# A change to a kernel

A Trainium2 kernel in raw Bass. Each change is traced through the code before it is run; then its result is given, and at the end why.

## The inputs

From the reference program:

~~~python
kernel_name = 'mk_prb_d1_jaxref_r8_52eec8'
~~~

The reference program's inputs, by name, type and shape:

~~~text
L0_attn_x: float32 [8, 1024, 128]
L0_attn_W_qkv: float32 [128, 384]
L0_attn_W_o: float32 [128, 128]
L0_ffn_centroids: float32 [8, 128]
L0_ffn_ln_g: float32 [8, 128]
L0_ffn_ln_b: float32 [8, 128]
L0_ffn_w1: float32 [8, 512, 128]
L0_ffn_b1: float32 [8, 512]
L0_ffn_w2: float32 [8, 128, 512]
L0_ffn_b2: float32 [8, 128]
~~~

## The kernel

This version passes the check below. Parts that the changes do not touch are left out, as marked.

~~~python
import concourse.bass as bass
from concourse import mybir
from contextlib import ExitStack
F32, BF16 = mybir.dt.float32, mybir.dt.bfloat16
I32, U32 = mybir.dt.int32, mybir.dt.uint32
ALU = mybir.AluOpType
ACT = mybir.ActivationFunctionType
AX = mybir.AxisListType.X
def reach(eng, sem, value):
    if value > 0:
        eng.wait_ge(sem, value)
def moe_attention_kernel(nc, x, w_qkv, w_o, centroids, ln_g, ln_b, w1, b1, w2, b2, out):
    B, L, D = x.shape
    E, F, _ = w1.shape
    P = 128
    H = 16
    DK = D // H
    NCH = L // P
    NT = B * NCH
    NTOK = B * L
    HALF = B // 2
    NQ = NT // HALF
    G = 4
    J = H // G
    FC = F // P
    NS = NT + E - 1
    ROW = D + 4
    RING = 8
    ROUNDS = (NS + RING - 1) // RING
    DEEP = 16
    EPS = 1e-5
    BATCH = G * HALF
    NB = NT // BATCH
    CH = 64
    NC = P // CH
    PAIRS = J // 2
    LATE = 9
    RT = 72
    assert RT >= NTOK // P + 1
    PAIR = 2
    NH = NT // PAIR
    ROUTED = LATE * HALF // PAIR
    STEPS = [(0, 0, B // 2), (0, B // 2, B)] + [(c, 0, B) for c in range(1, NCH)]
    RAW = 3
    x_v = x.rearrange("b (c p) d -> p c b d", p=P)
    slots_d = nc.dram_tensor("slots_d", ((E * RT + 1) * P, ROW), F32, kind="Internal").ap()
# ... lines 47 to 50 left out
    with ctx:
        def sb(name, shape, dt=F32):
            return ctx.enter_context(nc.sbuf_tensor(name, shape, dt))
        def sem(name):
            return ctx.enter_context(nc.semaphore(name))
        S = {}
        def s(name):
            if name not in S:
                S[name] = sem(name)
            return S[name]
        def bcast(v, axis, n):
            shape = list(v.shape)
            return v.unsqueeze(axis).to_broadcast(shape[:axis] + [n] + shape[axis:])
        WE = F + FC * D
# ... lines 65 to 69 left out
        wts = xT[:, :, :].rearrange("p t k -> p (t k)")
        wqkv = sb("wqkv", [P, 3 * D])
        wo = sb("wo", [P, D])
        ident = sb("ident", [P, P])
        causal = sb("causal", [P, CH])
        headmask = sb("headmask", [P, P])
        gmask = sb("gmask", [P, J * DK])
        eps = sb("eps", [P, 1])
        junk = sb("junk", [P, 1])
        small = sb("small", [E * FC + 3 * E, D])
        NSM = E * FC + 3 * E
        smallT = sb("smallT", [P, 2 * 32])
        b1T = sb("b1T", [P, E * FC])
        cenT = smallT[:, E * FC:E * FC + 32]
        gT = smallT[:, E * FC + E:E * FC + 2 * E]
        b2b = sb("b2b", [P, E, D])
        lbb = sb("lbb", [P, E, D])
        stats = sb("stats", [P, 2, B, 6])
        mv = sb("mv", [P, NT, 2])
        std = sb("std", [P, 2, B])
        rstd = sb("rstd", [P, NT])
        nmr = sb("nmr", [P, NT])
        qx = sb("qx", [P, 2, HALF, J, P])
        qT = sb("qT", [P, 2, HALF * P])
        kT = sb("kT", [P, 2, HALF * P])
        kn = sb("kn", [P, 2, HALF * D])
        sq = sb("sq", [P, HALF * D])
        kvar = sb("kvar", [P, HALF * H])
        kstd = sb("kstd", [P, HALF * H])
# ... lines 99 to 101 left out
        TW = NC * PAIRS * CH
        pr = sb("pr", [P, 2, G, PAIR * TW])
        y = sb("y", [P, 2, HALF * P])
        SW = J * DK
        GW = 64
# ... lines 107 to 111 left out
        w1raw = sb("w1raw", [P, RAW, FC, D])
# ... lines 113 to 123 left out
        notbefore = sb("notbefore", [P, P], BF16)
        onesb = sb("onesb", [P, P], BF16)
        desc = sb("desc", [P, E])
        iot_i = sb("iot_i", [P, NS], I32)
        iotk = sb("iotk", [P, NS])
        cnt = sb("cnt", [P, 2, E])
        cnt_i = sb("cnt_i", [P, E], I32)
        before = sb("before", [P, E, E])
        ahead = sb("ahead", [P, E, E])
        base = sb("base", [P, E], BF16)
        tail0_i = sb("tail0_i", [P, E], I32)
        tail_i = sb("tail_i", [P, E], I32)
        fold = sb("fold", [P, FC])
        id_i = sb("id_i", [P, NT], I32)
        tmp_nt = sb("tmp_nt", [P, NT])
        tmp_nt2 = sb("tmp_nt2", [P, NT])
        top = sb("top", [P, NT])
        pos_i = sb("pos_i", [P, NT], I32)
        eid_i = sb("eid_i", [P, NS + RING], I32)
        place = sb("place", [P, NS + 1])
        place_i = sb("place_i", [P, NS + 1], I32)
        xs = rows[:, 0:DEEP, :]
        empty = sb("empty", [P, ROW])
        xss = wide[:, 0:2 * D].rearrange("p (a d) -> p a d", a=2)
        xsT = wide[:, 2 * D:4 * D].rearrange("p (a d) -> p a d", a=2)
# ... lines 149 to 153 left out
        BANK = 512
        sc = ctx.enter_context(nc.psum_tensor("sc", [P, G * BANK], F32))
        SC = [sc[:, g * BANK:(g + 1) * BANK] for g in range(G)]
        banks = [ctx.enter_context(nc.psum_tensor(f"bank{i}", [P, BANK], F32)) for i in range(4)]
        FA, FB, Y = banks[0], banks[1], banks[2:4]
        RANK = HALF * GW
        def own_columns(up, par, c):
            v = vz[CH * up:CH * (up + 1), par, c, 0, 0, 0, 2 * DK * up:2 * DK * up + DK]
            return bass.AP(tensor=vz, offset=v.offset,
                           ap=[[2 * NC * HALF * G * PAIRS * SW, CH], [PAIRS * SW, HALF * G], [SW + DK, PAIRS], [1, DK]])
        def values_of(up, c):
            return vp[CH * c:CH * (c + 1), :].rearrange("p (q j d) -> p q j d", j=J, d=DK)[:, :, 2 * up:2 * up + 2, :]
        def by_act(h):
            return 1 if h < ROUTED else 0
        def inner(k):
            return SC[2 + k % 2] if k else FA
        def out_early(n):
            return n % 2 == 1 and n < 9
        block = ctx.enter_context(nc.Block())
        def expert_registers(eng):
            return [eng.alloc_register(f"expert{j}") for j in range(RING + 4)]
        def load_experts(eng, regs, i):
            eng.load(regs, eid_i[0:1, RING * i:RING * i + RING + 4])
            return [eng.snap(r, min_val=0, max_val=E - 1) for r in regs]
        @block.sync
        def _(sp):
            def load_tokens(c):
                if c == 2:
                    sp.wait_ge(s("lnx_act"), 2)
                if c > 2:
                    sp.wait_ge(s("lnx_act"), c)
                    sp.wait_ge(s("lnx_pool"), 2 * (c - 2))
                if c >= 2:
                    sp.wait_ge(s("lnx_dve"), c)
                sp.dma_start(xin[:, c % 2, :, :], x_v[:, c, :, :]).then_inc(s(f"x_in{c + 1}"), 16)
            def load_resid(n):
                half = n % 2
                reach(sp, s(f"attn_out{half}"), 16 * (n // 2))
                sp.dma_start(res[:, half, :, :], x_v[:, n // 2, half * HALF:(half + 1) * HALF, :])\
                  .then_inc(s(f"resid_in{half}"), 16)
            def load_expert(e):
                reach(sp, s("w1_ps"), e - RAW + 1)
                reach(sp, s("w2_ps"), e - RAW + 1)
                reach(sp, s("b1_fold"), e - RAW + 1)
                sp.dma_start(w1raw[:, e % RAW, :, :], w1.rearrange("e (c p) d -> p e c d", p=P)[:, e, :, :])\
                  .then_inc(s(f"w_in{e % RAW}"), 16)
                sp.dma_start(w2raw[:, e % RAW, :], w2.rearrange("e d f -> d e f")[:, e, :])\
                  .then_inc(s(f"w_in{e % RAW}"), 16)
            def fill_tails():
                sp.wait_ge(s("zero_ready"), 2)
                sp.dma_start(slots_d[E * RT * P:(E * RT + 1) * P, :], empty[:, :]).then_inc(s("tails"), 16)
                sp.wait_ge(s("tail_ready"), 1)
                regs = [sp.alloc_register(f"tail{e}") for e in range(E)]
                sp.load(regs, tail_i[0:1, 0:E])
                for e in range(E):
                    row = sp.snap(regs[e], min_val=0, max_val=((E - 1) * RT + RT - 1) * P)
                    sp.dma_start(slots_d[bass.ds(row, P), :], empty[:, :]).then_inc(s("tails"), 16)
            for st, (c, lo, hi) in enumerate(STEPS[:2]):
                sp.dma_start(xin[:, c, lo:hi, :], x_v[:, c, lo:hi, :]).then_inc(s(f"x_in{st}"), 16)
            sp.dma_start(wqkv[:, :], w_qkv).then_inc(s("wqkv_in"), 16)
            sp.dma_start(small[0:E * FC, :], b1.rearrange("e (c p) -> (e c) p", p=P)).then_inc(s("small_in"), 16)
            sp.dma_start(small[E * FC:E * FC + E, :], centroids).then_inc(s("small_in"), 16)
            sp.dma_start(small[E * FC + E:E * FC + 2 * E, :], ln_g).then_inc(s("small_in"), 16)
            sp.dma_start(small[E * FC + 2 * E:NSM, :], ln_b).then_inc(s("small_in"), 16)
            load_tokens(1)
            sp.dma_start(wo[:, :], w_o).then_inc(s("wo_in"), 16)
            load_resid(0)
            load_resid(1)
            load_tokens(2)
            def store_quad(n):
                c, half = n // 2, n % 2
                sp.wait_ge(s("res_ready"), n + 1)
                sp.dma_start(out_v[:, c, half * HALF:(half + 1) * HALF, :], res[:, half, :, :])\
                  .then_inc(s(f"attn_out{half}"), 16)
            for n in range(NQ - 1):
                if n + 3 < NCH:
                    load_tokens(n + 3)
                if n:
                    store_quad(n - 1)
                    load_resid(n + 1)
                if n == 2:
                    sp.dma_start(lbb[:, :, :], ln_b.partition_broadcast(P)).then_inc(s("lb_in"), 16)
                if n == 4:
                    sp.dma_start(b2b[:, :, :], b2.partition_broadcast(P)).then_inc(s("b2_in"), 16)
                if 3 <= n < 3 + RAW:
                    load_expert(n - 3)
                if n >= 9 and n - 9 + RAW < E:
                    load_expert(n - 9 + RAW)
                if n == LATE + 1:
                    fill_tails()
            tiles = [sp.alloc_register(f"tile{j}") for j in range(RING)]
            def load_slots(i):
                last = min(RING, NS - RING * i)
                sp.load(tiles[0:last], place_i[0:1, RING * i:RING * i + last])
                for j in range(last):
                    k = RING * i + j
                    a = k % DEEP
                    tile = sp.snap(tiles[j], min_val=0, max_val=E * RT)
                    reach(sp, s(f"out_done{a}"), 16 * (k // DEEP))
                    sp.dma_start(xs[:, a, :], slots_v[:, bass.ds(tile, 1), :]).then_inc(s(f"se_in{a}"), 16)
            sp.wait_ge(s("eid_ready"), 1)
            sp.wait_ge(s("tails"), 16 * (E + 1))
# ... lines 256 to 265 left out
        def _(pool):
# ... lines 267 to 298 left out
            def ln_norm(st, tiles):
                c = STEPS[st][0]
                pool.wait_ge(s("rstd_ready"), st + 1)
                for b in tiles:
                    t = c * B + b
                    last = pool.tensor_scalar(rows[:, t, 0:D], xin[:, c % 2, b, :], mv[:, t, 0:1], rstd[:, t:t + 1],
                                              ALU.subtract, ALU.mult)
                last.then_inc(s("lnx_pool"), 1)
            def values_own(n):
                pool.wait_ge(s("v_sb"), n + 1)
                reach(pool, s("av_ps"), 2 * (n - 1))
                if n == 0:
                    pool.wait_ge(s("vz_zero0"), NC)
                reach(pool, s("pr_even"), min(2 * n, ROUTED))
                for a in range(2):
                    reach(pool, s(f"scattered{a}"), 16 * ((sent[0] + 1 - a) // 2))
                pool.tensor_copy(own_columns(0, n % 2, 0), values_of(0, 0))
                pool.tensor_copy(own_columns(1, n % 2, 1), values_of(1, 1)).then_inc(s("vz_own"), 1)
                pool.wait_ge(s("vz_own"), n + 1)
            def mask_scores(h):
                pool.wait_ge(s("se_sb"), h + 1)
                pv = pr[:, h % 2, 0, :].rearrange("p (j t) -> p j t", t=CH)
                pool.tensor_tensor(pv, pv, bcast(causal[:, :], 1, PAIR * TW // CH), ALU.mult).then_inc(s("pr_even"), 1)
            def send_rows(count):
                for t in range(sent[0], min(NT, sent[0] + count)):
                    if t % BATCH == 0:
                        pool.wait_ge(s("route_done"), t // BATCH + 1)
                        pool.wait_ge(s("rows_done"), t // BATCH + 1)
                    pool.indirect_dma_start(slots_d, bass.IndirectOffsetOnAxis(ap=pos_i[:, t:t + 1], axis=0),
                                            rows[:, t, :], None, bounds_check=E * RT * P - 1, oob_is_err=False)\
                        .then_inc(s(f"scattered{t % 2}"), 16)
                    sent[0] = t + 1
            def state_middle(n):
                half = n % 2
                pool.wait_ge(s("dsta_sb"), n + 1)
                reach(pool, s("inter_ps"), n)
                if n < 2:
                    pool.tensor_copy(smid[:, :, :], dstate[:, 0, :, :]).then_inc(s("smid_ready"), 1)
                else:
                    pool.tensor_tensor(smid[:, :, :], state[:, half * HALF:(half + 1) * HALF, :], dstate[:, 0, :, :],
                                       ALU.add).then_inc(s("smid_ready"), 1)
            def state_end(n):
                half = n % 2
                pool.wait_ge(s("dstb_sb"), n + 1)
                pool.wait_ge(s("smid_ready"), n + 1)
                reach(pool, s("intera_ps"), n - 1)
                pool.tensor_tensor(state[:, half * HALF:(half + 1) * HALF, :], smid[:, :, :], dstate[:, 1, :, :],
                                   ALU.add).then_inc(s("state_ready"), 1)
# ... lines 347 to 388 left out
            def scatter_out(k):
                a = k % DEEP
                pool.wait_ge(s("ye_ready"), k + 1)
                pool.indirect_dma_start(out_rows,
                                        bass.IndirectOffsetOnAxis(ap=xs[:, a, D + 2:D + 3].bitcast(U32), axis=0),
                                        ye[:, a, :], None, bounds_check=NTOK - 1, oob_is_err=False,
                                        compute_op=ALU.add).then_inc(s(f"out_done{a}"), 16)
            for k in range(NS):
                scatter_out(k)
        @block.scalar
        def _(act):
            def ln_root(st):
                c, lo, hi = STEPS[st]
                act.wait_ge(s("mv_ready"), st + 1)
                if c >= 2:
                    act.wait_ge(s("rstd_ready"), c)
                nc.scalar.activation(std[:, c % 2, lo:hi], mv[:, c * B + lo:c * B + hi, 1], ACT.Sqrt, bias=eps[:, 0:1])\
                    .then_inc(s("std_ready"), 1)
            def ln_norm(st, tiles):
                c = STEPS[st][0]
                act.wait_ge(s("nmr_ready"), st + 1)
                for b in tiles:
                    t = c * B + b
                    last = nc.scalar.activation(rows[:, t, 0:D], xin[:, c % 2, b, :], ACT.Identity, bias=nmr[:, t:t + 1],
                                                scale=rstd[:, t:t + 1])
                last.then_inc(s("lnx_act"), 1)
            def xT_copy(u, bank):
                act.wait_ge(s("xT_ps"), u + 1)
                nc.scalar.activation(xT[:, HALF * u:HALF * (u + 1), :],
                                     bank[:, :].rearrange("p (i t) -> p i t", t=P), ACT.Copy).then_inc(s("xT_sb"), 1)
            def affT_copy(b):
                act.wait_ge(s("affT_ps"), b + 1)
                reach(act, s("aff_ps"), b)
                nc.scalar.activation(affT[:, :], Y[0][:, :], ACT.Copy).then_inc(s("affT_sb"), 1)
            def q_expand(n, j):
                if j == 0:
                    act.wait_ge(s("q_ps"), n + 1)
                    reach(act, s("sc_ps"), 2 * (n - 1))
                ins = nc.scalar.activation(qx[:, n % 2, :, j, :], FA[:, :].rearrange("p (i t) -> p i t", t=P), ACT.Copy,
                                           scale=gmask[:, j * DK:j * DK + 1])
                if j == J - 1:
                    ins.then_inc(s("qx_sb"), 1)
            def q_copy(n):
                reach(act, s("inter_ps"), n - 1)
                nc.scalar.activation(qT[:, n % 2, :], FA[:, :], ACT.Copy).then_inc(s("qT_sb"), 1)
            def k_square(n):
                act.wait_ge(s("kn_sb"), n + 1)
                reach(act, s("kvar_ready"), n)
                nc.scalar.activation(sq[:, :], kn[:, n % 2, :], ACT.Square).then_inc(s("sq_ready"), 1)
            def k_root(n):
                act.wait_ge(s("kvar_ready"), n + 1)
                reach(act, s("krs_ready"), n)
                nc.scalar.activation(kstd[:, :], kvar[:, :], ACT.Sqrt, scale=1.0 / DK, bias=eps[:, 0:1])\
                    .then_inc(s("kstd_ready"), 1)
            def second_root(b):
                act.wait_ge(s("var2_ready"), b + 1)
                tiles = slice(b * BATCH, (b + 1) * BATCH)
                nc.scalar.activation(tmp_nt2[:, tiles], tmp_nt[:, tiles], ACT.Sqrt, bias=eps[:, 0:1])\
                    .then_inc(s("std2_ready"), 1)
            def score_copy(h):
                act.wait_ge(s("sc_ps"), h + 1)
                reach(act, s("av_ps"), h - 1)
                nc.scalar.activation(pr[:, h % 2, 0, :], SC[0], ACT.Copy).then_inc(s("se_sb"), 1)
            def values_own(n):
                act.wait_ge(s("v_sb"), n + 1)
                reach(act, s("av_ps"), 2 * (n - 1))
                nc.scalar.activation(own_columns(0, n % 2, 0), values_of(0, 0), ACT.Copy)
                nc.scalar.activation(own_columns(1, n % 2, 1), values_of(1, 1), ACT.Copy).then_inc(s("vz_own"), 1)
            def values_across(n):
                act.wait_ge(s("v_sb"), n + 1)
                if n < 2:
                    act.wait_ge(s(f"vz_zero{n}"), NC)
                reach(act, s("av_ps"), 2 * (n - 1))
                nc.scalar.activation(own_columns(0, n % 2, 1), values_of(0, 1), ACT.Copy)
                nc.scalar.activation(own_columns(1, n % 2, 0), values_of(1, 0), ACT.Copy).then_inc(s("vz_across"), 1)
            def small_copy():
                act.wait_ge(s("small_ps"), 1)
                nc.scalar.activation(smallT[:, 0:NSM], Y[1][:, 0:NSM], ACT.Copy).then_inc(s("small_sb"), 1)
            def kT_copy(n):
                act.wait_ge(s("kT_ps"), n + 1)
                reach(act, s("sc_ps"), 2 * (n - 1))
                nc.scalar.activation(kT[:, n % 2, :], FB[:, :], ACT.Copy).then_inc(s("kT_sb"), 1)
            def kn_copy(n):
                act.wait_ge(s("kn_ps"), n + 1)
                reach(act, s("ds_ps"), n - 1)
                nc.scalar.activation(kn[:, n % 2, :], FB[:, :], ACT.Copy).then_inc(s("kn_sb"), 1)
            def y_copy(n):
                act.wait_ge(s("av_ps"), 2 * n + 2)
                reach(act, s("out_ps"), n - 1)
                nc.scalar.activation(y[:, n % 2, :], Y[n % 2][:, :], ACT.Copy).then_inc(s("y_sb"), 1)
            def w1_copy(e):
                act.wait_ge(s("w1_ps"), e + 1)
                nc.scalar.activation(wts[:, WE * e:WE * e + F], FA[:, :], ACT.Copy, scale=gT[:, e:e + 1])\
                    .then_inc(s("w1_sb"), 1)
            def w2_copy(e):
                act.wait_ge(s("w2_ps"), e + 1)
                act.wait_ge(s("v_ps"), 2 * e + 2)
                nc.scalar.activation(wts[:, WE * e + F:WE * (e + 1)], FB[:, :], ACT.Copy).then_inc(s("w2_sb"), 1)
            act.wait_ge(s("eps_ready"), 1)
            nc.scalar.activation(junk[:, :], eps[:, :], ACT.Sqrt)
            ln_root(0)
            ln_norm(0, (0, 1))
            ln_root(1)
            xT_copy(0, SC[0])
            ln_norm(1, (4, 5))
            act.wait_ge(s("masks_ready"), 1)
# ... lines 495 to 534 left out
                    if more:
                        values_across(n + 1)
                    if norm:
                        xT_copy(2 * n + 2, FA)
                        xT_copy(2 * n + 3, FB)
                    elif n - 7 < E:
                        w1_copy(n - 7)
                        w2_copy(n - 7)
                    if more and n + 1 >= LATE:
                        values_own(n + 1)
                    if n == 0:
                        small_copy()
            def se_xT(k):
                act.wait_ge(s("sex_ps"), k + 1)
                reach(act, s("h_ps"), k - 1)
                nc.scalar.activation(xsT[:, k % 2, :], SC[k % 2][:, 0:P], ACT.Copy).then_inc(s("sex_sb"), 1)
            def se_xT_first():
                act.wait_ge(s("sex_ps"), 2)
                nc.scalar.activation(xsT[:, :, :], FB[:, 0:2 * P].rearrange("p (a t) -> p a t", t=P), ACT.Copy)\
                    .then_inc(s("sex_sb"), 2)
            def se_relu(k, e):
                act.wait_ge(s("h_ps"), k + 1)
                reach(act, s("d_ps"), k - 1)
                for c in range(FC):
                    last = nc.scalar.activation(ht[:, k % 2, c * P:(c + 1) * P], inner(k)[:, c * P:(c + 1) * P],
                                                ACT.Relu, bias=b1T[:, bass.ds(e * FC + c, 1)])
                last.then_inc(s("ht_sb"), 1)
            def se_gates(i):
                last = min(RING, NS - RING * i)
                for j in range(last):
                    k = RING * i + j
                    act.wait_ge(s(f"se_in{k % DEEP}"), 16 * (k // DEEP + 1))
                a = RING * i % DEEP
                nc.scalar.activation(xs[:, a:a + last, D + 1], xs[:, a:a + last, D + 1], ACT.Sigmoid)\
                    .then_inc(s("gates"), 1)
            act.wait_ge(s("eid_ready"), 1)
            regs = expert_registers(act)
            e = load_experts(act, regs, 0)
            act.wait_ge(s("b1_fold"), E)
            nc.scalar.activation(junk[:, :], eps[:, :], ACT.Sigmoid)
            y_copy(NQ - 1)
            se_xT_first()
            se_relu(0, e[2])
            se_gates(0)
            for i in range(ROUNDS):
                if i:
                    e = load_experts(act, regs, i)
                for a in range(min(RING, NS - RING * i)):
                    k = RING * i + a
                    if k:
                        se_relu(k, e[a + 2])
                    if k + 2 < NS:
                        se_xT(k + 2)
                    if a == RING // 2 and i + 1 < ROUNDS:
                        se_gates(i + 1)
        @block.vector
        def _(dve):
            chain = [0]
            def link(ins):
                chain[0] += 1
                ins.then_inc(s("dve_chain"), 1)
                dve.wait_ge(s("dve_chain"), chain[0])
            nc.vector.memset(eps[:, :], EPS).then_inc(s("eps_ready"), 1)
            nc.vector.memset(onesb[:, :], 1.0)
            for e in range(E):
# ... lines 600 to 602 left out
            for e in range(E):
                nc.vector.memset(desc[:, e:e + 1], float(E - e))
                nc.vector.memset(before[:, e, e:E], 0.0)
                if e:
                    nc.vector.memset(before[:, e, 0:e], 1.0)
            nc.vector.memset(smallT[:, NSM:2 * 32], 0.0).then_inc(s("small_sb"), 1)
            nc.vector.memset(rows[:, :, D + 3], 0.0)
            for c in range(NC):
                nc.vector.memset(vz[:, 0, c, :, :, :, :], 0.0).then_inc(s("vz_zero0"), 1)
            def ln_stats(st, tiles):
                c, lo, hi = STEPS[st]
                dve.wait_ge(s(f"x_in{st}"), 16)
                for b in tiles:
                    last = nc.vector.bn_stats(stats[:, c % 2, b, :], xin[:, c % 2, b, :])
                if tiles[-1] == hi - 1:
                    last.then_inc(s("stats_done"), 1)
            def ln_moments(st):
                c, lo, hi = STEPS[st]
                dve.wait_ge(s("stats_done"), st + 1)
                for b in range(lo, hi):
                    last = nc.vector.bn_aggr(mv[:, c * B + b, :], stats[:, c % 2, b, :])
                last.then_inc(s("mv_ready"), 1)
            def ln_inverse(st):
                c, lo, hi = STEPS[st]
                dve.wait_ge(s("std_ready"), st + 1)
                nc.vector.reciprocal(rstd[:, c * B + lo:c * B + hi], std[:, c % 2, lo:hi]).then_inc(s("rstd_ready"), 1)
                dve.wait_ge(s("rstd_ready"), st + 1)
            def ln_shift(st):
                c, lo, hi = STEPS[st]
                nc.vector.scalar_tensor_tensor(out=nmr[:, c * B + lo:c * B + hi], in0=mv[:, c * B + lo:c * B + hi, 0],
                                               scalar=-1.0, in1=rstd[:, c * B + lo:c * B + hi], op0=ALU.mult,
                                               op1=ALU.mult).then_inc(s("nmr_ready"), 1)
            def ln_norm(st, tiles):
                c = STEPS[st][0]
                for b in tiles:
                    t = c * B + b
                    last = nc.vector.tensor_scalar(rows[:, t, 0:D], xin[:, c % 2, b, :], mv[:, t, 0:1], rstd[:, t:t + 1],
                                                   ALU.subtract, ALU.mult)
                last.then_inc(s("lnx_dve"), 1)
# ... lines 642 to 644 left out
            nc.vector.tensor_reduce(out=gmask[:, :], in_=headmask[:, :].rearrange("p (g k) -> p k g", g=G), axis=AX,
                                    op=ALU.add).then_inc(s("masks_ready"), 1)
            ln_inverse(0)
            ln_shift(0)
# ... lines 649 to 661 left out
            def kT_copy(n):
                dve.wait_ge(s("kT_ps"), n + 1)
                reach(dve, s("sc_ps"), 2 * (n - 1))
                nc.vector.tensor_copy(kT[:, n % 2, :], FB[:, :]).then_inc(s("kT_sb"), 1)
            def kn_copy(n):
                dve.wait_ge(s("kn_ps"), n + 1)
                reach(dve, s("ds_ps"), n - 1)
                nc.vector.tensor_copy(kn[:, n % 2, :], FB[:, :]).then_inc(s("kn_sb"), 1)
            def k_var(n):
                dve.wait_ge(s("sq_ready"), n + 1)
                nc.vector.tensor_reduce(out=kvar[:, :], in_=sq[:, :].rearrange("p (h d) -> p h d", d=DK), axis=AX,
                                        op=ALU.add).then_inc(s("kvar_ready"), 1)
            def k_rstd(n):
                dve.wait_ge(s("kstd_ready"), n + 1)
                nc.vector.reciprocal(krs[:, :], kstd[:, :]).then_inc(s("krs_ready"), 1)
            def v_scale(n, bank):
                dve.wait_ge(s("v_ps"), n + 1)
                dve.wait_ge(s("krs_ready"), n + 1)
                reach(dve, s("ds_ps"), n)
                reach(dve, s("vz_own"), n)
                reach(dve, s("vz_across"), n)
                nc.vector.tensor_tensor(vp[:, :].rearrange("p (q d) -> p q d", d=DK),
                                        bank[:, :].rearrange("p (q d) -> p q d", d=DK), bcast(krs[:, :], 2, DK),
                                        ALU.mult).then_inc(s("v_sb"), 1)
            def score_mask(h):
                dve.wait_ge(s("sc_ps"), h + 1)
                reach(dve, s("av_ps"), h - 1)
                a = by_act(h)
                for b in range(PAIR if h == NH - 1 else 1):
                    w = slice(b * TW, (b + 1) * TW) if h == NH - 1 else slice(0, PAIR * TW)
                    j = (w.stop - w.start) // CH
                    nc.vector.tensor_tensor(pr[:, h % 2, a:G, w].rearrange("p g (j t) -> p g j t", t=CH),
                                            sc[:, a * BANK:G * BANK].rearrange("p (g w) -> p g w", w=BANK)[:, :, w]
                                            .rearrange("p g (j t) -> p g j t", t=CH),
                                            bcast(bcast(causal[:, :], 1, j), 1, G - a), ALU.mult).then_inc(s("so_sb"), 1)
            def dstate_first(n):
                dve.wait_ge(s("ds_ps"), n + 1)
                reach(dve, s("smid_ready"), n)
                nc.vector.tensor_tensor(dstate[:, 0, :, :], Y[n % 2][:, 0:HALF * GW].rearrange("p (i k) -> p i k", k=GW),
                                        bcast(smask[:, :], 1, HALF), ALU.mult).then_inc(s("dsta_sb"), 1)
            def dstate_second(n):
                reach(dve, s("state_ready"), n)
                nc.vector.tensor_tensor(dstate[:, 1, :, :], FA[:, 0:HALF * GW].rearrange("p (i k) -> p i k", k=GW),
                                        bcast(smask[:, :], 1, HALF), ALU.mult).then_inc(s("dstb_sb"), 1)
            def state_steps(n):
                st = state[:, (n % 2) * HALF:(n % 2 + 1) * HALF, :]
                dve.wait_ge(s("dsta_sb"), n + 1)
                reach(dve, s("inter_ps"), n)
                nc.vector.tensor_tensor(smid[:, :, :], st, dstate[:, 0, :, :], ALU.add).then_inc(s("smid_ready"), 1)
                if n < NQ - 2:
                    dve.wait_ge(s("smid_ready"), n + 1)
                    dve.wait_ge(s("dstb_sb"), n + 1)
                    reach(dve, s("intera_ps"), n - 1)
                    nc.vector.tensor_tensor(st, smid[:, :, :], dstate[:, 1, :, :], ALU.add).then_inc(s("state_ready"), 1)
            def result(n):
                half = n % 2
                dve.wait_ge(s("out_ps"), n + 1)
                dve.wait_ge(s(f"resid_in{half}"), 16 * (n // 2 + 1))
                nc.vector.tensor_tensor(res[:, half, :, :], Y[n % 2][:, :].rearrange("p (i d) -> p i d", d=D),
                                        res[:, half, :, :], ALU.add).then_inc(s("res_ready"), 1)
            def b1_fold(e):
                dve.wait_ge(s("w1_ps"), e + 1)
                dve.wait_ge(s("lb_in"), 16)
                for c in range(FC):
                    last = nc.vector.scalar_tensor_tensor(out=w1raw[:, e % RAW, c, :], in0=w1raw[:, e % RAW, c, :], scalar=1.0,
                                                          in1=lbb[:, e, :], op0=ALU.mult, op1=ALU.mult,
                                                          accum_out=fold[:, c:c + 1])
                link(last)
                nc.vector.tensor_tensor(b1T[:, e * FC:(e + 1) * FC], smallT[:, e * FC:(e + 1) * FC], fold[:, :],
                                        ALU.add).then_inc(s("b1_fold"), 1)
            def over_e(v):
                return bcast(v, 2, E)
            def over_t(v, n=NT):
                return bcast(v, 1, n)
            def aff_copy(b):
                dve.wait_ge(s("aff_ps"), b + 1)
                nc.vector.tensor_copy(aff[:, b * BATCH:(b + 1) * BATCH, :].rearrange("p (g i) e -> p i g e", g=G),
                                      Y[0][:, :].rearrange("p (i g r) -> p i g r", i=HALF, g=G)[:, :, :, 0:E])\
                    .then_inc(s("aff_sb"), 1)
            def choose(b):
                tiles = slice(b * BATCH, (b + 1) * BATCH)
                dve.wait_ge(s("aff_sb"), b + 1)
                link(nc.vector.tensor_reduce(out=rows[:, tiles, D + 1], in_=aff[:, tiles, :], axis=AX, op=ALU.max))
                link(nc.vector.tensor_tensor(rt1[:, :, :], aff[:, tiles, :], over_e(rows[:, tiles, D + 1]), ALU.is_ge))
                link(nc.vector.tensor_tensor(rt1[:, :, :], rt1[:, :, :], over_t(desc[:, :], BATCH), ALU.mult))
                link(nc.vector.tensor_reduce(out=top[:, tiles], in_=rt1[:, :, :], axis=AX, op=ALU.max))
                link(nc.vector.tensor_tensor(ohb[:, tiles, :], rt1[:, :, :], over_e(top[:, tiles]), ALU.is_equal))
# ... lines 749 to 768 left out
            def second_norm(b):
                tiles = slice(b * BATCH, (b + 1) * BATCH)
                link(nc.vector.tensor_tensor(tmp_nt[:, tiles], rstd[:, tiles], rstd[:, tiles], ALU.mult))
                nc.vector.tensor_tensor(tmp_nt[:, tiles], tmp_nt[:, tiles], mv[:, tiles, 1], ALU.mult)\
                    .then_inc(s("var2_ready"), 1)
            def second_rstd(b):
                tiles = slice(b * BATCH, (b + 1) * BATCH)
                dve.wait_ge(s("std2_ready"), b + 1)
                nc.vector.reciprocal(rows[:, tiles, D], tmp_nt2[:, tiles]).then_inc(s("rows_done"), 1)
            def ranks(b):
                dve.wait_ge(s("rank_ps"), b + 1)
                if b == NB - 1:
                    link(nc.vector.tensor_scalar(cnt_i[:, :], FA[:, RANK + BATCH * E:RANK + BATCH * E + E], float(P - 1), None, ALU.add))
                nc.vector.tensor_tensor(rank[:, :, :], FA[:, RANK:RANK + BATCH * E].rearrange("p (t e) -> p t e", e=E),
                                        ohb[:, b * BATCH:(b + 1) * BATCH, :], ALU.mult).then_inc(s("rank_sb"), 1)
            def places(b):
                tiles = slice(b * BATCH, (b + 1) * BATCH)
                dve.wait_ge(s("rank_sb"), b + 1)
                link(nc.vector.tensor_reduce(out=top[:, tiles], in_=rank[:, :, :], axis=AX, op=ALU.add))
                nc.vector.tensor_copy(pos_i[:, tiles], top[:, tiles]).then_inc(s("route_done"), 1)
            def tiles_of_experts():
                nc.vector.scalar_tensor_tensor(out=tail_i[:, :], in0=cnt_i[:, :], scalar=float(1 - P), in1=tail0_i[:, :],
                                               op0=ALU.add, op1=ALU.add).then_inc(s("tail_ready"), 1)
                dve.wait_ge(s("tail_ready"), 1)
                link(nc.vector.tensor_scalar(cnt_i[:, :], cnt_i[:, :], 7, None, ALU.arith_shift_right))
                link(nc.vector.tensor_copy(cnt[:, 0, :], cnt_i[:, :]))
                link(nc.vector.tensor_tensor(ahead[:, :, :], over_t(cnt[:, 0, :], E), before[:, :, :], ALU.mult))
                link(nc.vector.tensor_reduce(out=cnt[:, 1, :], in_=ahead[:, :, :], axis=AX, op=ALU.add))
                link(nc.vector.tensor_tensor(cnt[:, 1, :], cnt[:, 0, :], cnt[:, 1, :], ALU.add))
            def slots_begun():
                link(nc.vector.tensor_scalar(cnt[:, 0, :], cnt[:, 0, :], -1.0, float(RT), ALU.mult, ALU.add))
                link(nc.vector.tensor_tensor(eidf, over_t(cnt[:, 1, :], NS), bcast(iotk[:, :], 2, E), ALU.is_le))
            def experts_of_slots():
                link(nc.vector.tensor_reduce(out=place[:, 0:NS], in_=eidf, axis=AX, op=ALU.add))
                link(nc.vector.tensor_scalar(eid_i[:, 2:NS + 2], place[:, 0:NS], float(E - 1), None, ALU.min))
            def places_of_slots():
                link(nc.vector.tensor_tensor(eidf, eidf, over_t(cnt[:, 0, :], NS), ALU.mult))
            def slots_placed():
                link(nc.vector.tensor_reduce(out=place[:, 0:NS], in_=eidf, axis=AX, op=ALU.add))
                link(nc.vector.tensor_tensor(place[:, 0:NS], place[:, 0:NS], iotk[:, :], ALU.add))
                nc.vector.tensor_scalar(place_i[:, 0:NS], place[:, 0:NS], float(E * RT), None, ALU.min)\
                    .then_inc(s("eid_ready"), 1)
            def se_scale(k):
                a = k % DEEP
                dve.wait_ge(s(f"se_in{a}"), 16 * (k // DEEP + 1))
                reach(dve, s("sex_ps"), k - 1)
                nc.vector.tensor_scalar(xss[:, k % 2, :], xs[:, a, 0:D], xs[:, a, D:D + 1], None, ALU.mult)\
                    .then_inc(s("xss_ready"), 1)
            def se_weights(k, e):
                reach(dve, s("d_ps"), k - 2)
                nc.vector.tensor_copy(ws[:, k % 3, :], wts[:, bass.ds(e * WE, WE)]).then_inc(s("ws_ready"), 1)
            def se_shift(k, e):
                a = k % DEEP
                reach(dve, s("ye_ready"), k - 1)
                dve.wait_ge(s("gates"), k // RING + 1)
                nc.vector.scalar_tensor_tensor(out=yb[:, k % 2, :], in0=b2b[:, e, :], scalar=xs[:, a, D + 1:D + 2],
                                               in1=xs[:, a, 0:D], op0=ALU.mult, op1=ALU.add).then_inc(s("yb_ready"), 1)
            def se_result(k):
                a = k % DEEP
                reach(dve, s(f"out_done{a}"), 16 * (k // DEEP))
                dve.wait_ge(s("yb_ready"), k + 1)
                dve.wait_ge(s("d_ps"), k + 1)
                nc.vector.scalar_tensor_tensor(out=ye[:, a, :], in0=banks[k % 2][:, 0:D],
                                               scalar=xs[:, a, D + 1:D + 2], in1=yb[:, k % 2, :], op0=ALU.mult,
                                               op1=ALU.add).then_inc(s("ye_ready"), 1)
            kT_copy(0)
            ln_stats(2, range(4))
# ... lines 836 to 839 left out
            k_rstd(0)
            v_scale(0, Y[1])
            nc.vector.tensor_scalar(notbefore[:, :], ones_v[:, :], 1.0, None, ALU.subtract)
            nc.vector.tensor_copy(iotk[:, :], iot_i[:, :])
            nc.vector.tensor_copy(rows[:, :, D + 2].bitcast(I32), id_i[:, :])
            for h in range(NH):
                n = h // 2
                more = n + 1 < NQ
                norm = n + 1 < NCH
                stat = n + 2 < NCH
                if h % 2 == 0:
                    if n == NQ - 1:
                        b1_fold(E - 1)
                        dstate_first(n)
                        score_mask(h)
                    else:
                        score_mask(h)
                        dstate_first(n)
                    if n < NQ - 2:
                        dstate_second(n)
                    if n in (3, 5, 7, 9):
                        ranks(n // 2 - 1)
                    if n >= LATE:
                        state_steps(n)
                    if norm:
# ... lines 865 to 874 left out
                    if n == LATE:
                        tiles_of_experts()
                    if n == LATE + 1:
                        slots_begun()
                    if n == LATE + 2:
                        experts_of_slots()
                    if n == LATE + 3:
                        places_of_slots()
                    if n == LATE + 4:
                        slots_placed()
                    if n and out_early(n):
                        result(n - 1)
                    if n >= 8 and n + 1 < NQ:
                        b1_fold(n - 8)
                else:
                    if more:
                        k_var(n + 1)
                    score_mask(h)
                    if more:
                        k_rstd(n + 1)
                        v_scale(n + 1, FB)
                    if n == NQ - 1:
                        dve.wait_ge(s("w1_sb"), E)
                        dve.wait_ge(s("w2_sb"), E)
                        se_weights(0, e[2])
                        se_weights(1, e[3])
# ... lines 901 to 937 left out
        def _(pe):
            mm = nc.tensor.matmul
            pe.wait_ge(s("ident_ready"), 1)
            def keep_busy(count):
                for _ in range(count):
                    nc.tensor.transpose(SC[3][:, 0:P], ident[:, :], ident[:, :])
            keep_busy(22)
            def small_transpose():
                pe.wait_ge(s("small_in"), 64)
                nc.tensor.transpose(Y[1][:, 0:NSM], small[:, :], ident[0:NSM, 0:NSM]).then_inc(s("small_ps"), 1)
            def x_transpose(u, bank):
                pe.wait_ge(s("lnx_act") if u < 2 else s("lnx_pool"), u + 1 if u < 2 else u - 1)
                if u >= 2 and u % 2:
                    pe.wait_ge(s("lnx_act"), u // 2 + 2)
                if u < 2 or u % 2:
                    pe.wait_ge(s("lnx_dve"), u + 1 if u < 2 else u // 2 + 2)
                for i in range(HALF):
                    last = nc.tensor.transpose(bank[:, i * P:(i + 1) * P], rows[:, HALF * u + i, 0:D], ident[:, :])
                last.then_inc(s("xT_ps"), 1)
            def affinities(b):
                n = 2 * b + 1
                pe.wait_ge(s("res_ready"), n)
                pe.wait_ge(s("xT_sb"), HALF * (b + 1))
                pe.wait_ge(s("small_sb"), 2)
                for g in range(G):
                    u = G * b + g
                    last = mm(Y[0][32 * g:32 * (g + 1), :], cenT, xT[:, HALF * u:HALF * (u + 1), :]
                              .rearrange("p i t -> p (i t)"), start=True, stop=True)
                last.then_inc(s("affT_ps"), 1)
            def affinities_back(b):
                pe.wait_ge(s("affT_sb"), b + 1)
                for i in range(HALF):
                    last = nc.tensor.transpose(Y[0][:, i * P:(i + 1) * P], affT[:, i * P:(i + 1) * P], ident[:, :])
                last.then_inc(s("aff_ps"), 1)
            def first_left(n):
                pe.wait_ge(s("xT_sb") if n + 1 < NCH else s("w1_sb"), 2 * n + 3 if n + 1 < NCH else n - 6)
            def second_left(n):
                pe.wait_ge(s("xT_sb") if n + 1 < NCH else s("w2_sb"), 2 * n + 4 if n + 1 < NCH else n - 6)
            def q_project(n):
                if n:
                    pe.wait_ge(s("dstb_sb"), min(n, NQ - 2))
                if n in (4, 6, 8, 10):
                    pe.wait_ge(s("rank_sb"), n // 2 - 1)
                mm(FA[:, :], wqkv[:, 0:D], xT[:, HALF * n:HALF * (n + 1), :].rearrange("p i t -> p (i t)"), start=True,
                   stop=True).then_inc(s("q_ps"), 1)
            def kT_project(n):
                if n == 1:
                    pe.wait_ge(s("kn_sb"), 1)
                elif n:
                    second_left(n - 2)
                pe.wait_ge(s("xT_sb"), n + 1)
                mm(FB[:, :], wqkv[:, D:2 * D], xT[:, HALF * n:HALF * (n + 1), :].rearrange("p i t -> p (i t)"), start=True,
                   stop=True).then_inc(s("kT_ps"), 1)
            def k_transpose(n):
                pe.wait_ge(s("kT_sb"), n + 1)
                for i in range(HALF):
                    last = nc.tensor.transpose(FB[:, i * D:(i + 1) * D], kT[:, n % 2, i * P:(i + 1) * P], ident[:, :])
                last.then_inc(s("kn_ps"), 1)
            def v_project(n, bank):
                if n:
                    pe.wait_ge(s("kn_sb"), n + 1)
                for i in range(HALF):
                    last = mm(bank[:, i * D:(i + 1) * D], xT[:, HALF * n + i, :], wqkv[:, 2 * D:3 * D], start=True, stop=True)
                last.then_inc(s("v_ps"), 1)
            def w1_transpose(e):
                pe.wait_ge(s(f"w_in{e % RAW}"), 32 * (e // RAW + 1))
                for c in range(FC):
                    last = nc.tensor.transpose(FA[:, c * P:(c + 1) * P], w1raw[:, e % RAW, c, :], ident[:, :])
                last.then_inc(s("w1_ps"), 1)
            def w2_transpose(e):
                for c in range(FC):
                    last = nc.tensor.transpose(FB[:, c * P:(c + 1) * P], w2raw[:, e % RAW, c * P:(c + 1) * P], ident[:, :])
                last.then_inc(s("w2_ps"), 1)
# ... lines 1011 to 1049 left out
            def bank_y_free(n):
                reach(pe, s("res_ready"), n - 1)
                if n % 2 == 0 and 2 <= n <= 8:
                    pe.wait_ge(s("aff_sb"), n // 2)
            def inter_first(n):
                half = n % 2
                if n >= 2:
                    pe.wait_ge(s("dsta_sb"), n + 1)
                    pe.wait_ge(s("state_ready"), n - 1)
                    pe.wait_ge(s("qT_sb"), n + 1)
                    for i in range(HALF):
                        for a in range(P // GW):
                            r = slice(GW * a, GW * (a + 1))
                            last = mm(Y[half][r, i * P:i * P + CH], state[r, half * HALF + i, :],
                                      qT[r, half, i * P:i * P + CH], start=(i == 0), stop=False)
                    last.then_inc(s("intera_ps"), 1)
            def inter_second(n):
                half = n % 2
                pe.wait_ge(s("smid_ready"), n + 1)
                pe.wait_ge(s("qT_sb"), n + 1)
                for i in range(HALF):
                    for a in range(P // GW):
                        r = slice(GW * a, GW * (a + 1))
                        last = mm(Y[half][r, i * P + CH:(i + 1) * P], smid[r, i, :], qT[r, half, i * P + CH:(i + 1) * P],
                                  start=False, stop=False)
                last.then_inc(s("inter_ps"), 1)
# ... lines 1076 to 1097 left out
            def output(n):
                pe.wait_ge(s("y_sb"), n + 1)
                for i in range(HALF):
                    last = mm(Y[n % 2][:, i * D:(i + 1) * D], y[:, n % 2, i * P:(i + 1) * P], wo[:, :], start=True, stop=True)
                last.then_inc(s("out_ps"), 1)
            def rank_tokens(b):
                tiles = slice(b * BATCH, (b + 1) * BATCH)
                pe.wait_ge(s("counted"), b + 1)
                to = FA[:, RANK:RANK + BATCH * E]
                mm(to, notbefore[:, :], ohb[:, tiles, :].rearrange("p t e -> p (t e)"), start=True, stop=False)
                mm(to, onesb[:, :], total[:, tiles, :].rearrange("p t e -> p (t e)"), start=False, stop=False)
                last = mm(to.rearrange("p (t e) -> p t e", e=E), onesb[:, :], bcast(base[:, :], 1, BATCH), start=False,
                          stop=True)
                if b == NB - 1:
                    last = mm(FA[:, RANK + BATCH * E:RANK + BATCH * E + E], onesb[:, :], total[:, NT - 1, :], start=True, stop=True)
                last.then_inc(s("rank_ps"), 1)
# ... lines 1114 to 1167 left out
            def se_trans(k):
                pe.wait_ge(s("xss_ready"), k + 1)
                reach(pe, s("sex_sb"), k - 1)
                to = SC[k % 2][:, 0:P] if k > 1 else FB[:, k * P:(k + 1) * P]
                nc.tensor.transpose(to, xss[:, k % 2, :], ident[:, :]).then_inc(s("sex_ps"), 1)
            def se_up(k):
                pe.wait_ge(s("sex_sb"), k + 1)
                pe.wait_ge(s("ws_ready"), k + 1)
                reach(pe, s("ht_sb"), k - 1)
                for c in range(FC):
                    last = mm(inner(k)[:, c * P:(c + 1) * P], ws[:, k % 3, c * P:(c + 1) * P], xsT[:, k % 2, :],
                              start=True, stop=True)
                last.then_inc(s("h_ps"), 1)
            def se_down(k):
                pe.wait_ge(s("ht_sb"), k + 1)
                reach(pe, s("ye_ready"), k - 1)
                for c in range(FC):
                    last = mm(banks[k % 2][:, 0:D], ht[:, k % 2, c * P:(c + 1) * P],
                              ws[:, k % 3, F + c * D:F + (c + 1) * D], start=(c == 0), stop=(c == FC - 1))
                last.then_inc(s("d_ps"), 1)
# ... lines 1188 to 1204 left out
_INS = ["L0_attn_x", "L0_attn_W_qkv", "L0_attn_W_o", "L0_ffn_centroids", "L0_ffn_ln_g", "L0_ffn_ln_b", "L0_ffn_w1",
        "L0_ffn_b1", "L0_ffn_w2", "L0_ffn_b2"]
def kernel(**inputs):
# ... lines 1208 to 1213 left out
    for name in _INS:
        a = _np.ascontiguousarray(inputs[name])
        arrays[f"in_{name}_dram"] = a
        args.append(nc.dram_tensor(f"in_{name}_dram", a.shape, _mybir.dt.from_np(a.dtype), kind="ExternalInput").ap())
    args.append(nc.dram_tensor("out_dram", inputs["L0_attn_x"].shape, _mybir.dt.from_np(_np.dtype("float32")),
# ... lines 1219 to 1223 left out
~~~

## The check

Each version is built for the chip and then run in the instruction-level simulator with its race detector on. The run must end, and the outputs must be finite and agree with the reference within bounds. A version can fail by a data race, a semaphore race, a deadlock, NaN or inf, wrong values, a read of memory that it has not written, or a refusal by the build. The simulator fills memory that was never written with NaN and refuses most reads of bytes that still belong to an earlier tile.

## Change 1, to the kernel above

~~~diff
--- before.py
+++ after.py
@@ -79,11 +79,10 @@
         small = sb("small", [E * FC + 3 * E, D])
         NSM = E * FC + 3 * E
         smallT = sb("smallT", [P, 2 * 32])
-        b1T = sb("b1T", [P, E * FC])
         cenT = smallT[:, E * FC:E * FC + 32]
         gT = smallT[:, E * FC + E:E * FC + 2 * E]
+        lbT = smallT[:, E * FC + 2 * E:E * FC + 3 * E]
         b2b = sb("b2b", [P, E, D])
-        lbb = sb("lbb", [P, E, D])
         stats = sb("stats", [P, 2, B, 6])
         mv = sb("mv", [P, NT, 2])
         std = sb("std", [P, 2, B])
@@ -133,7 +132,6 @@
         base = sb("base", [P, E], BF16)
         tail0_i = sb("tail0_i", [P, E], I32)
         tail_i = sb("tail_i", [P, E], I32)
-        fold = sb("fold", [P, FC])
         id_i = sb("id_i", [P, NT], I32)
         tmp_nt = sb("tmp_nt", [P, NT])
         tmp_nt2 = sb("tmp_nt2", [P, NT])
@@ -194,7 +192,6 @@
             def load_expert(e):
                 reach(sp, s("w1_ps"), e - RAW + 1)
                 reach(sp, s("w2_ps"), e - RAW + 1)
-                reach(sp, s("b1_fold"), e - RAW + 1)
                 sp.dma_start(w1raw[:, e % RAW, :, :], w1.rearrange("e (c p) d -> p e c d", p=P)[:, e, :, :])\
                   .then_inc(s(f"w_in{e % RAW}"), 16)
                 sp.dma_start(w2raw[:, e % RAW, :], w2.rearrange("e d f -> d e f")[:, e, :])\
@@ -231,8 +228,6 @@
                 if n:
                     store_quad(n - 1)
                     load_resid(n + 1)
-                if n == 2:
-                    sp.dma_start(lbb[:, :, :], ln_b.partition_broadcast(P)).then_inc(s("lb_in"), 16)
                 if n == 4:
                     sp.dma_start(b2b[:, :, :], b2.partition_broadcast(P)).then_inc(s("b2_in"), 16)
                 if 3 <= n < 3 + RAW:
@@ -478,8 +473,7 @@
                 nc.scalar.activation(y[:, n % 2, :], Y[n % 2][:, :], ACT.Copy).then_inc(s("y_sb"), 1)
             def w1_copy(e):
                 act.wait_ge(s("w1_ps"), e + 1)
-                nc.scalar.activation(wts[:, WE * e:WE * e + F], FA[:, :], ACT.Copy, scale=gT[:, e:e + 1])\
-                    .then_inc(s("w1_sb"), 1)
+                nc.scalar.activation(wts[:, WE * e:WE * e + F], FA[:, :], ACT.Copy).then_inc(s("w1_sb"), 1)
             def w2_copy(e):
                 act.wait_ge(s("w2_ps"), e + 1)
                 act.wait_ge(s("v_ps"), 2 * e + 2)
@@ -544,20 +538,18 @@
                         values_own(n + 1)
                     if n == 0:
                         small_copy()
-            def se_xT(k):
+            def se_xT(k, e):
                 act.wait_ge(s("sex_ps"), k + 1)
                 reach(act, s("h_ps"), k - 1)
-                nc.scalar.activation(xsT[:, k % 2, :], SC[k % 2][:, 0:P], ACT.Copy).then_inc(s("sex_sb"), 1)
-            def se_xT_first():
-                act.wait_ge(s("sex_ps"), 2)
-                nc.scalar.activation(xsT[:, :, :], FB[:, 0:2 * P].rearrange("p (a t) -> p a t", t=P), ACT.Copy)\
-                    .then_inc(s("sex_sb"), 2)
+                of = SC[k % 2][:, 0:P] if k > 1 else FB[:, k * P:(k + 1) * P]
+                nc.scalar.activation(xsT[:, k % 2, :], of, ACT.Identity, scale=gT[:, bass.ds(e, 1)],
+                                     bias=lbT[:, bass.ds(e, 1)]).then_inc(s("sex_sb"), 1)
             def se_relu(k, e):
                 act.wait_ge(s("h_ps"), k + 1)
                 reach(act, s("d_ps"), k - 1)
                 for c in range(FC):
                     last = nc.scalar.activation(ht[:, k % 2, c * P:(c + 1) * P], inner(k)[:, c * P:(c + 1) * P],
-                                                ACT.Relu, bias=b1T[:, bass.ds(e * FC + c, 1)])
+                                                ACT.Relu, bias=smallT[:, bass.ds(e * FC + c, 1)])
                 last.then_inc(s("ht_sb"), 1)
             def se_gates(i):
                 last = min(RING, NS - RING * i)
@@ -570,10 +562,10 @@
             act.wait_ge(s("eid_ready"), 1)
             regs = expert_registers(act)
             e = load_experts(act, regs, 0)
-            act.wait_ge(s("b1_fold"), E)
             nc.scalar.activation(junk[:, :], eps[:, :], ACT.Sigmoid)
             y_copy(NQ - 1)
-            se_xT_first()
+            se_xT(0, e[2])
+            se_xT(1, e[3])
             se_relu(0, e[2])
             se_gates(0)
             for i in range(ROUNDS):
@@ -584,7 +576,7 @@
                     if k:
                         se_relu(k, e[a + 2])
                     if k + 2 < NS:
-                        se_xT(k + 2)
+                        se_xT(k + 2, e[a + 4])
                     if a == RING // 2 and i + 1 < ROUNDS:
                         se_gates(i + 1)
         @block.vector
@@ -719,16 +711,6 @@
                 dve.wait_ge(s(f"resid_in{half}"), 16 * (n // 2 + 1))
                 nc.vector.tensor_tensor(res[:, half, :, :], Y[n % 2][:, :].rearrange("p (i d) -> p i d", d=D),
                                         res[:, half, :, :], ALU.add).then_inc(s("res_ready"), 1)
-            def b1_fold(e):
-                dve.wait_ge(s("w1_ps"), e + 1)
-                dve.wait_ge(s("lb_in"), 16)
-                for c in range(FC):
-                    last = nc.vector.scalar_tensor_tensor(out=w1raw[:, e % RAW, c, :], in0=w1raw[:, e % RAW, c, :], scalar=1.0,
-                                                          in1=lbb[:, e, :], op0=ALU.mult, op1=ALU.mult,
-                                                          accum_out=fold[:, c:c + 1])
-                link(last)
-                nc.vector.tensor_tensor(b1T[:, e * FC:(e + 1) * FC], smallT[:, e * FC:(e + 1) * FC], fold[:, :],
-                                        ALU.add).then_inc(s("b1_fold"), 1)
             def over_e(v):
                 return bcast(v, 2, E)
             def over_t(v, n=NT):
@@ -849,7 +831,6 @@
                 stat = n + 2 < NCH
                 if h % 2 == 0:
                     if n == NQ - 1:
-                        b1_fold(E - 1)
                         dstate_first(n)
                         score_mask(h)
                     else:
@@ -884,8 +865,6 @@
                         slots_placed()
                     if n and out_early(n):
                         result(n - 1)
-                    if n >= 8 and n + 1 < NQ:
-                        b1_fold(n - 8)
                 else:
                     if more:
                         k_var(n + 1)
~~~

### Trace

1. The diff, in order.
- Allocation: `b1T`, `lbb` and `fold` go. `lbT` names `smallT` columns `E*FC+2E` to `E*FC+3E`.
- `load_expert`: the wait on `b1_fold` goes.
- SP loop: the DMA into `lbb` (semaphore `lb_in`) goes.
- `w1_copy`: `scale=gT[:, e:e+1]` goes.
- ACT: `se_xT(k, e)` gains a `gT` scale and an `lbT` bias, reading FB for k below 2. `se_xT_first` goes. `se_relu` takes its bias from `smallT`. The wait on `b1_fold` at `E` goes.
- The calls become `se_xT(0, e[2])`, `se_xT(1, e[3])` and `se_xT(k + 2, e[a + 4])`.
- DVE: the `b1_fold` function and its two call sites go.

2. Algebra. Before, the hidden layer was relu((w1·g) x + (b1 + w1·ln_b)). After, it is relu(w1 (g·x + ln_b) + b1). These are equal. `xsT` is the transpose of `xss`, so the feature index is on the partitions. `gT` and `lbT` hold one feature per partition (D is 128) and one expert per column. ACTIVATE computes func(scale·in + bias), which is the wanted affine with `ACT.Identity`. `se_down` reads `ht` and `ws`, not `xsT`. `se_shift` adds `xs[:, a, 0:D]` and never used `xsT`. The gain is applied once, since `w1_copy` drops it.

3. Are the `lbT` bytes written? `small[E*FC+2E:NSM]` is loaded from `ln_b`. `small_transpose` waits for `small_in` at 64, which is four DMAs of 16. The transpose puts row r into column r, and `small_copy` writes columns `0:NSM`, where `NSM = E*FC + 3*E`. So `lbT` ends exactly at NSM. The bias columns `e*FC+c` match `b1.rearrange("e (c p) -> (e c) p")`.

4. ACT reads `smallT` after its own write in `small_copy`; does a semaphore separate them? `affinities` makes PE wait for `small_sb` at 2. Those two increments are the DVE memset and, by its name, the ACT copy, so both must have completed. PE issues the routing transposes far later, and `se_xT(0, ...)` waits for `sex_ps`. A chain ACT write, `small_sb`, PE, `sex_ps`, ACT read exists. The DVE memset covers columns from NSM up and does not touch these.

5. Expert indices. `experts_of_slots` writes `eid_i[:, 2:NS+2]`, so slot k lies at k+2. Round i loads from `RING*i`, hence slot k = 8i+a is `e[a+2]`, and slot k+2 is `e[a+4]`. First trip: k=0 prepares slot 2 with `e[4]`. At a=7, `e[11]` is needed, and `expert_registers` allocates RING+4 = 12, indices 0 to 11. The guard `k + 2 < NS` keeps the entry at k+4 below NS+2, inside the written range. The priming calls use `e[2]` and `e[3]` for slots 0 and 1. All agree.

6. Operand rules. Scale and bias are `[128,1]` float32 SBUF operands, and the Trainium skill's page on ScalarE allows per-partition pointers for both. A register-chosen bias was already used by `se_relu`. A register-chosen scale is the same sort of SBUF pattern, with snapped bounds 0 to E-1. SBUF use falls.

7. Removed waits. DVE no longer rewrites `w1raw`, so only PE reads it; `w1_ps` at e-RAW+1 protects its reload. `w1_sb` and `w2_sb` are still awaited before `se_weights`. The ACT wait on `b1_fold` protected `b1T`, which is gone. `link` counts its own increments, so dropping links is consistent. No remaining printed line waits on `b1_fold` or `lb_in`.

8. Counts on `sex_sb`. The old first copy added 2 at once; now two copies add 1 each. `se_up(0)` waits for 1 and reads only `xsT[:, 0]`, writing FA, while `se_xT(1)` may read FB: separate banks. `se_up(1)` waits for 2. `se_trans(2)` waits for 1 and writes SC[0]. `se_down(1)` writes FB only after `ht_sb` at 2, and `se_relu(1)` follows `se_xT(1)` on ACT. A middle trip, k=8: `se_xT(8)` waits for `sex_ps` 9 and `h_ps` 7, so `se_up(6)` has finished with `xsT` slot 0. The last trip skips preparation by its guard.

9. Is FB safe between the first two slots? `se_xT(0)` waits only for `sex_ps` at 1 and reads FB columns 0 to 127. `se_trans(1)` writes FB columns 128 to 255, waiting for `xss_ready` at 2; `reach(sex_sb, 0)` is no wait. Bytes are disjoint, but the Trainium skill's PSUM page says two engines on one bank and quadrant collide whatever the columns. The old copy waited for 2.

10. Could another line order them? Just before, ACT runs `y_copy(NQ - 1)`, waiting for `av_ps` at 2·NQ. If both transposes are issued before the last value products, in-order PE completion makes that wait cover them. If they are issued after, nothing printed orders them. The PE call order is left out, and the products are partly left out. Using FB instead of SC[0] and SC[1] for the first two slots fits transposes issued while the score banks are still live, which supports the first reading without proving it.

11. `xsT` lies in `wide`. The earlier tenants' lines are left out, but `se_xT(0)` follows `eid_ready`, `y_copy(NQ - 1)` and `sex_ps`. The wait weakens only from the second transpose to the first.

12. Weighing. Arithmetic, indices, written bytes and counts hold. The riskiest new access is the FB read in `se_xT(0)` beside `se_trans(1)`; the candidate closing line is `act.wait_ge(s("av_ps"), 2 * n + 2)` in `y_copy`, conditional on unseen PE order. No certain failure is found, so the forecast is a pass, with an FB bank conflict as the main alternative.

Verdict before the run: it passes the check (chance of passing: 69 in 100).

### Result

The version failed with a data race.

~~~text
PsumBankConflict: PSUM bank conflict (core 0): Activation READ(bank1) and the earlier PE WRITE(bank1) both use PSUM bank 5, partitions 0-31, and nothing orders them: the earlier instruction is PE instruction #2955 and engine Activation is only synchronized with PE instructions through #2954.
Prior Instruction I-11983 :  PE Matmult wait:S[xss_ready]>=2 out=[dt.float32@bank1_set+128:[[512, 128], [1, 128]]] in=[dt.float32@ident_set:[[128, 128], [1, 128]], dt.float32@wide_set+128:[[568, 128], [1, 128]]] start_tensor_calc=True stop_tensor_calc=True is_transpose=True tile_size=(128, 128) tile_position=(0, 0)  update:S[sex_ps]++1
Current Instruction I-2264 : ACT Activation out=[dt.float32@wide_set+256:[[568, 128], [1, 128]]] in=[dt.float32@bank1_set:[[512, 128], [1, 128]], dt.float32@smallT_set:R[Activation_tmp_2256][[64, 128], [1, 1]], dt.float32@smallT_set:R[Activation_tmp_2262][[64, 128], [1, 1]], 0] func=ActivationFunctionType.Identity  update:S[sex_sb]++1
~~~

## Trying a fix

Step 9 found this: bank1 is FB, the write on `xss_ready` 2 at +128 is `se_trans(1)`, PE #2955, and the ACT read is `se_xT(0)`, synchronized only through #2954. The first copy needs `sex_ps` at 2; elsewhere successive slots use different SC banks.

~~~diff
--- before.py
+++ after.py
@@ -540,5 +540,5 @@
                         small_copy()
             def se_xT(k, e):
-                act.wait_ge(s("sex_ps"), k + 1)
+                act.wait_ge(s("sex_ps"), max(k + 1, 2))
                 reach(act, s("h_ps"), k - 1)
                 of = SC[k % 2][:, 0:P] if k > 1 else FB[:, k * P:(k + 1) * P]
~~~

The maximum raises only slot 0's wait, from 1 to 2, so both FB transposes end before either copy reads. The old `se_xT_first` used that same count before its first `sex_sb` increment, so no new deadlock is expected. `se_down(1)` still follows both FB reads through `ht_sb` at 2. A fault hidden so far, such as in the new `smallT` operands or unseen PE lines, is the remaining risk; a pass is likely. Chance of passing: 88 in 100.

The patched version passed the check.

The run confirms that raising slot 0's wait closes the bank conflict and that no further fault shows in the simulator; the patched version was not run on a chip. It is a cure, and the gain and `ln_b` stay in `se_xT` as the change intended. It gives up the overlap of the first copy with the second transpose. A wait on `sex_sb` before the write in `se_trans(1)` would be the other place to mend; whether that could deadlock depends on the PE call order, which is left out.

## Why change 1 failed

The rule that decides, from the Trainium skill's PSUM page, goes by bank and 32-partition quadrant. Before the change, `act.wait_ge(s("sex_ps"), 2)` in `se_xT_first` came before the one read of both halves. On a chip, a TensorE write overlapping a ScalarE read there raises `PSUM_COLLISION` and can corrupt the read, even at disjoint columns. That overlap was not run on a chip.

The trace in hindsight. Step 9 found the exact pair and the right rule, and noted that "The old copy waited for 2". Step 10 then leaned against it on the thought that "If both transposes are issued before the last value products, in-order PE completion makes that wait cover them". That order was supposed, with the choice of FB taken as its support. The message refutes it: with `y_copy(NQ - 1)` already passed, ACT was still not synchronized with the second transpose.

Step 12 called `act.wait_ge(s("av_ps"), 2 * n + 2)` the candidate closing line, conditional on unseen order, and still forecast a pass, with the FB bank conflict as the main alternative. The printed evidence leaned the other way: `se_xT_first` came after `y_copy(NQ - 1)` and still waited for `sex_ps` at 2, and the diff removes that wait. Step 9's finding should have been the forecast. Steps 2, 3 and 5, on algebra, written bytes and indices, hold.

To carry over. When one PSUM read that waited for several TensorE writes is split into reads with a count each, check whether a later write still lands in the same bank and quadrant while the first read runs. Disjoint columns do not separate them, and a wait that the reader makes for something else closes the gap only if its increment is shown to follow that write. A wait that holds the write until the read has ended closes it too.
